# A change to a kernel

A Trainium2 kernel in raw Bass. Each change is traced through the code before it is run; then its result is given, and at the end why.

## The inputs

From the reference program:

~~~python
kernel_name = 'mk_gnn_resnorm_d2_gnn_r8_2a0757'
~~~

The reference program's inputs, by name, type and shape:

~~~text
x: float32 [12500, 128]
src: int32 [200000]
dst: int32 [200000]
edge_attr_128: float32 [200000, 128]
L0_gnn_W_l: float32 [128, 128]
L0_gnn_W_r: float32 [128, 128]
L0_gnn_att: float32 [4, 32]
L0_gnn_bias: float32 [128]
L0_gnn_ln_gamma: float32 [128]
L0_gnn_ln_beta: float32 [128]
L1_gnn_W1: float32 [128, 128]
L1_gnn_b1: float32 [128]
L1_gnn_W2: float32 [128, 128]
L1_gnn_b2: float32 [128]
~~~

## The kernel

This version passes the check below. Parts that the changes do not touch are left out, as marked.

~~~python
from contextlib import ExitStack
import concourse.bass as bass
from concourse import mybir
F32 = mybir.dt.float32
I32 = mybir.dt.int32
ALU = mybir.AluOpType
ACT = mybir.ActivationFunctionType
AX = mybir.AxisListType
P = 128
D = 128
H = 4
C = D // H
T = 8
G = P * T
U = 4
UP = 10
R = 5
HC = C + 1
WC = H * HC + H
NA = 48
DW = D + H
PITCH = 144
BIG = 2.0 ** 112
GAT_SLOPE, MLP_SLOPE, EPS = 0.2, 0.01, 1e-5
SOFT_LINKS = 5
EXTRA = 0
LAST = 2
# ... lines 28 to 36 stand in the diff
    def __init__(self, j, c, u=U, share=None):
        self.j, self.c, self.u, self.share = j, c, u, share
    def __add__(self, n):
        return Group(self.j, self.c + n, self.u, self.share)
    def times(self, a, b=0):
        return a * self.c + b if self.j is None else self.j * (self.u * a) + (a * self.c + b)
    def use(self, a, b, ring=U):
        at = a * (self.c // ring) + b
        return at if self.j is None else self.j * (a * (self.u // ring)) + at
    def at_least(self, n):
        return self.j is not None or self.c >= n
def node_loop(eng, pairs, stages):
    def steps(j, numbers):
        for c in numbers:
            for stage, lag in stages:
                if j is not None or 0 <= c - lag < pairs:
                    stage(Group(j, c - lag, UP))
    steps(None, range(UP))
    with eng.Fori(0, pairs // UP - 1) as j:
        steps(j, range(UP, 2 * UP))
    steps(None, range(pairs, pairs + max(lag for _, lag in stages)))
def sweep(eng, groups, step, ends=None, layer=0, back=1):
    def part(tag, j, first, steps, lo, n):
        regs = []
        if ends is not None:
            regs = [eng.alloc_register(f"ends{layer}_{tag}_{k}") for k in range(2 * n)]
            eng.load(regs, ends[0:1, bass.ds(2 * first if j is None else j * (2 * U), 2 * n)])
        for c in steps:
            step(Group(j, c), lambda g: (regs[2 * (g.c - lo)], regs[2 * (g.c - lo) + 1]))
    part("head", None, 0, range(back), 0, max(2, back))
    with eng.Fori(0, groups // U - 1) as j:
        part("body", j, 0, range(back, U + back), 0, U + max(2, back))
    base = groups - U
    part("tail", None, base, range(base + back, groups + back), base, U)
def walk(eng, tag, groups, step, back, extra=0, wants=(), stops=()):
    loops = (groups - back) // U
    pool = []
    def part(j, steps, last, share=None):
        held, used = [], 0
        for table, width, lag, limit in wants:
            lo, hi = max(steps[0] - lag, 0), min(last - lag, limit)
            n = max(hi - lo, 0) * width
            while len(pool) < used + n:
                pool.append(eng.alloc_register(f"{tag}_{len(pool)}"))
            regs, used = pool[used:used + n], used + n
            if n:
                eng.load(regs, table[0:1, bass.ds(lo * width if j is None else j * (U * width) + lo * width, n)])
            held.append((lo, width, regs))
        def near(k, g):
            lo, width, regs = held[k]
            return regs[(g.c - lo) * width:(g.c - lo + 1) * width]
        for c in steps:
            step(Group(j, c, share=share), near)
    part(None, range(back), back)
    for share, (lo, hi) in enumerate(zip((0, *stops), (*stops, loops))):
        with eng.Fori(lo, hi) as j:
            part(j, range(back, back + U), back + U, share)
    part(None, range(back + U * loops, groups + extra + back), groups + extra + back)
def further_windows(eng, n, span, body):
    eng.reg_mov(n, 1)
    with eng.While(lambda: eng.snap(n) <= eng.snap(span[1])):
        body()
        eng.reg_add(n, n, 1)
def wait_alone(eng, waits, sem, value):
    eng.wait_ge(sem, value)
    eng.sem_inc(waits, 1)
class Chain:
    def __init__(self, eng, sem):
        self.eng, self.sem, self.base, self.n = eng, sem, 0, 0
    def at(self, base, n=0):
        self.base, self.n = base, n
    def mark(self, ins):
        self.n += 1
        ins.then_inc(self.sem, 1)
    def link(self, ins):
        self.mark(ins)
        self.eng.wait_ge(self.sem, self.base + self.n)
def build(nc, a, out, edges, groups, blocks):
    nodes, real = blocks * P, REAL
    pairs = blocks // 2
    assert groups % U == 0 and groups > U and pairs % UP == 0 and pairs > UP
    assert nodes - 2 * UP * P <= real <= nodes - SPAN
    assert edges % T == 0 and 0 < groups * G - edges < G
    last_edges = edges - (groups - 1) * G
    tiles_of_last = -(-last_edges // P)
    def tiles(g):
        return tiles_of_last if g.j is None and g.c == groups - 1 else T
    ctx = ExitStack()
    with ctx:
        def sb(name, shape, dt=F32):
            return ctx.enter_context(nc.sbuf_tensor(name, shape, dt))
        def pb(name, shape):
            return ctx.enter_context(nc.psum_tensor(name, shape, F32))
        xl_table = nc.dram_tensor("xl_table", (nodes, DW), F32, kind="Internal").ap()
        xr_table = nc.dram_tensor("xr_table", (nodes + P, D), F32, kind="Internal").ap()
        sums_table = nc.dram_tensor("sums_table", (nodes + P, WC), F32, kind="Internal").ap()
        e_table = nc.dram_tensor("e_table", (nodes, H), F32, kind="Internal").ap()
# ... lines 134 to 140 stand in the diff
        stage = nc.dram_tensor("stage", (fetched, STAGED), F32, kind="Internal").ap()
        rows = [sb(f"rows{s}", [P, T, PITCH]) for s in range(U)]
        ident = sb("ident", [P, P])
        iota_i = sb("iota_i", [P, P], I32)
        node_row = sb("node_row", [P, P])
        ids_i = sb("ids_i", [P, blocks], I32)
        node_id = sb("node_id", [P, blocks])
        w_lr = sb("w_lr", [P, 2 * D + H])
        w1, w2 = sb("w1", [P, D]), sb("w2", [P, D])
        att = sb("att", [P, D])
        att_col = sb("att_col", [P, 1])
        att_heads = sb("att_heads", [P, NA])
        first_row = sb("first_row", [1, P])
        bias, gamma, beta, b2 = (sb(n, [P, D]) for n in ("bias", "gamma", "beta", "b2"))
        b1 = sb("b1", [P, 1])
        warm = sb("warm", [P, 1])
        one = sb("one", [P, 1])
        zero = sb("zero", [P, 1])
        eps = sb("eps", [P, 1])
        ends_i = sb("ends_i", [1, 2 * groups], I32)
        firsts = sb("firsts", [P, groups])
        first_f = sb("first_f", [1, groups])
        ones = sb("ones", [1, P])
        spans = sb("spans", [1, 2 * groups], I32)
        starts = sb("starts", [1, groups + EXTRA + 2], I32)
        spots = groups // U + LAST
        homes = sb("homes", [1, spots + 2], I32)
        xr = sb("xr", [P, blocks + 1, D])
        sums = sb("sums", [P, blocks, WC])
        e_self = sb("e_self", [P, blocks, H])
        src_idx = [sb(f"src_idx{s}", [P, T], I32) for s in range(U)]
        dst_near = [sb(f"dst_near{s}", [P, T + 2], I32) for s in range(U)]
        dst_row = [sb(f"dst_row{s}", [P, G + T], I32) for s in range(U)]
        xr_win = [sb(f"xr_win{s}", [P, D]) for s in range(U)]
        xr_more = sb("xr_more", [P, D])
        node_of = [sb(f"node_of{s}", [P, G]) for s in range(2)]
        edge_of = [sb(f"edge_of{s}", [P, T, P]) for s in range(2)]
        relu_h = [sb(f"relu_h{s}", [P, T, D]) for s in range(2)]
# ... lines 179 to 213 left out
        def S(name):
            if name not in sems:
                sems[name] = nc.alloc_semaphore(name)
            return sems[name]
# ... lines 218 to 227 left out
        xr_rows = xr_table[0:nodes, :].rearrange("(q p b) d -> p q (b d)", b=2, p=P)
        sums_blocks = sums_table[0:nodes, :].rearrange("(j q p b) k -> j p q b k", q=UP, b=2, p=P)
        def slots(t, width=D):
            flat = t[:, 0:G].bitcast(F32) if t in dst_row else \
                t[:, :, :].rearrange("p t d -> p (t d)") if len(t.shape) == 3 else t[:, :]
            return [flat[:, k:k + 2 * width].rearrange("p (b d) -> p b d", b=2)
                    for k in range(0, G - 2 * width + 1, 2 * width)]
# ... lines 235 to 249 left out
        with nc.Block() as block:
            @block.sync
            def _(sp):
                for t, n in ((w_lr[:, 0:D], "W_l"), (w_lr[:, DW:DW + D], "W_r")):
                    sp.dma_start(t, a[n]).then_inc(S("products_in"), 16)
                def load(q):
                    if q.at_least(2 * R):
                        sp.wait_ge(S("x_taken"), q.times(1, 1 - 2 * R))
                    s = q.c % (2 * R)
                    sp.dma_start(ring_x[s], x_pair[q.times(1)]).then_inc(S(f"x_in{s}"), 16)
                def store(q):
# ... lines 261 to 263 left out
                    if s == R - 1:
                        sp.wait_ge(S("xr_ready"), q.times(1, 1))
                        sp.dma_start(xr_rows[:, bass.ds(q.times(1, 1 - R), R), :], xr_of[:, bass.ds(q.times(1, 1 - R), R), :])\
                          .then_inc(S("xr_out"), 16)
                for g in range(AHEAD):
                    sp.dma_start(src_idx[g][:, :], bass.AP(a["src"].tensor, g * G, [[T, P], [1, T]]))\
                      .then_inc(S(f"src_in0{g}"), 16)
                node_loop(sp, pairs, [(load, 0), (store, 7)])
            @block.gpsimd
            def _(pool):
# ... lines 274 to 286 left out
            def _(pe):
                pe.wait_ge(S("ident_ready"), 1)
                def across(q):
                    pe.wait_ge(S(f"x_in{q.c % (2 * R)}"), q.use(16, 16, 2 * R))
                    if q.at_least(2):
# ... lines 292 to 296 left out
                def product(q):
                    pe.wait_ge(S("xT_ready"), q.times(1, 1))
                    if not q.at_least(1):
                        pe.wait_ge(S("products_in"), 32)
                        pe.wait_ge(S("linear_ready"), 1)
                    if q.at_least(2):
# ... lines 303 to 312 left out
            def _(act):
# ... lines 314 to 318 left out
                ends = a["dst"][1:1 + groups * G].rearrange("(o g e) -> o g e", o=1, e=G)
                end_of = ends_i[:, :].rearrange("o (g k) -> o g k", k=2)
                with nc.allow_non_contiguous_dma(reason="one number of each group"):
                    act.dma_start(end_of[:, :, 0:1], ends[:, :, 0:1]).then_inc(S("ends_in"), 16)
                    act.dma_start(end_of[:, 0:groups - 1, 1:2], ends[:, 0:groups - 1, G - 1:G]).then_inc(S("ends_in"), 16)
# ... lines 324 to 326 left out
                act.dma_start(xr_table[nodes:nodes + P, :], win[:, 0:D]).then_inc(S("pad_out"), 16)
                for first in range(real, nodes, P):
                    n = min(P, nodes - first)
                    act.dma_start(x1_table[first:first + n, :], win[0:n, 0:D]).then_inc(S("pad_out"), 16)
# ... lines 331 to 335 left out
                def copy_out(q):
                    s = q.c % R
                    act.wait_ge(S("lr_ready"), q.times(1, 1))
                    if q.at_least(R):
# ... lines 340 to 346 left out
                act.wait_ge(S("pad_out"), 16 + 16 * -(-(nodes - real) // P))
            @block.vector
            def _(v):
# ... lines 350 to 383 left out
                passed, limits, step_on = (prod[:, :, :].rearrange("p t d -> p (t d)")[0:1, k:k + groups + EXTRA] for k in (0, 256, 512))
# ... lines 385 to 389 left out
                v.tensor_scalar(starts[:, 1:groups + EXTRA], passed[:, 0:groups + EXTRA - 1], -float(nodes - P), -1.0,
                                ALU.max, ALU.mult)
                rest = starts[:, groups + EXTRA + 1:groups + EXTRA + 2]
                link(v.tensor_scalar(rest, passed[:, groups + EXTRA - 1:groups + EXTRA], float(real + P - 1), None, ALU.add))
                link(v.tensor_scalar(rest, rest, 7, None, ALU.arith_shift_right))
                link(v.tensor_scalar(starts[:, groups + EXTRA:groups + EXTRA + 1], passed[:, groups + EXTRA - 1:groups + EXTRA],
# ... lines 396 to 402 left out
                v.tensor_scalar(homes[:, 1:spots], passed[:, 0:spots - 1], -float(nodes - SPAN), -1.0, ALU.max, ALU.mult)
# ... lines 404 to 438 left out
        def piece(k, at, width=2 * D):
            return msets[:, k, at:at + width]
# ... lines 441 to 449 left out
        def at_rows(table, eng, start, width):
            at = eng.snap(start, min_val=0, max_val=nodes - SPAN)
            return bass.AP(table.tensor, at * width, [[2 * width, P], [1, 2 * width]])
        def load_rows(eng, start, k, landed):
            for at, table, width in ((at_x, a["x"], D), (at_xl, xl_table, DW), (at_pair + 2 * H, e_table, H)):
                eng.dma_start(piece(k, at, 2 * width), at_rows(table, eng, start, width)).then_inc(S(landed), 16)
        def stats_at(k0, k1):
            return msets[:, k0:k1, at_stat:at_stat + 24].rearrange("p f (b s) -> p f b s", b=2)
        def merge_phase(g):
            return 0 if not g.at_least(1) else (g.c - 1) % U + 1
# ... lines 460 to 464 left out
        def left_over(eng, tag, body, left, size, span=None):
            n, n16 = eng.alloc_register(f"{tag}_n"), eng.alloc_register(f"{tag}_n16")
            if span is None:
                span = [eng.alloc_register(f"{tag}_start"), eng.alloc_register(f"{tag}_count")]
                eng.load(span, left)
            eng.reg_mov(n16, 16)
            def one_window():
                body(span[0], lambda: eng.snap(n, min_val=1, max_val=1 << 20), lambda: eng.snap(n16, min_val=1, max_val=1 << 20))
# ... lines 473 to 475 left out
        def add_up(pe, bank, parts):
            for k, part in enumerate(parts):
# ... lines 478 to 559 left out
        def load_group(sp, g):
            s, n = g.c % U, tiles(g)
            sp.wait_ge(S("dst_taken0"), g.times(1, 1))
            sp.dma_start(dst_near[s][:, 0:n + 2], bass.AP(a["dst"].tensor, g.times(G), [[n, P], [1, n + 2]]))\
              .then_inc(S(f"near_in0{s}"), 16)
            sp.dma_start(dst_row[s][:, 0:n * P + 2], bass.AP(a["dst"].tensor, g.times(G), [[0, P], [1, n * P + 2]]))\
              .then_inc(S(f"row_in0{s}"), 16)
        def load_sources(sp, g):
            s, n = g.c % U, tiles(g)
            sp.wait_ge(S("src_taken0"), g.times(1, 2))
            sp.dma_start(src_idx[s][:, 0:n], bass.AP(a["src"].tensor, g.times(G), [[n, P], [1, n]]))\
              .then_inc(S(f"src_in0{s}"), 16)
        with nc.Block() as block:
            @block.sync
            def _(sp):
                base, n, n_more, home = (sp.alloc_register(r) for r in ("sp_base", "sp_n", "sp_n_more", "sp_home"))
                sp.reg_mov(n_more, 0)
                def window(first):
                    rows_at = sp.snap(first, min_val=0, max_val=nodes - 1)
                    return bass.AP(xr_table.tensor, rows_at * D, [[D, P], [1, D]])
                def step(g, near):
                    if g.j is None and g.c >= groups:
                        return
                    if merge_phase(g) == 3:
                        m = merge_of(g)
                        sp.load([home], homes[0:1, bass.ds(m.times(1), 1)])
# ... lines 586 to 591 left out
                    if not g.at_least(1):
# ... lines 593 to 595 left out
                    def further():
                        sp.reg_add(base, base, P)
                        sp.reg_add(n_more, n_more, 1)
                        wait_alone(sp, sp_waits, S("xr_more_used"), sp.snap(n_more, min_val=1, max_val=1 << 20))
                        sp.dma_start(xr_more[:, :], window(base)).then_inc(S("xr_more_in"), 16)
                    further_windows(sp, n, span, further)
                    if not (g.j is None and g.c + AHEAD >= groups):
                        load_sources(sp, g + AHEAD)
                sweep(sp, groups, step, spans)
                last_homes = [sp.alloc_register(f"sp_home{k}") for k in range(LAST)]
                sp.load(last_homes, homes[0:1, spots - LAST:spots])
                for k in range(LAST):
                    load_rows(sp, last_homes[k], 1 + k, "last_rows_in")
                for s in range(BACK):
                    sp.wait_ge(S(f"rows_free0{s}"), groups // U + 1)
                    sp.dma_start(src_idx[s][:, :], bass.AP(a["src"].tensor, s * G, [[T, P], [1, T]]))\
                      .then_inc(S(f"src_in1{s}"), 16)
            @block.gpsimd
            def _(pool):
                tables_stored(pool, ("xl",))
                def gather(s, n):
                    for t in range(n):
                        pool.indirect_dma_start(rows[s][:, t, 0:DW], None, xl_table[:, :],
                                                bass.IndirectOffsetOnAxis(ap=src_idx[s][:, t:t + 1], axis=0))\
# ... lines 620 to 630 left out
            def _(pe):
                n, n_hide, n_in, n_sum, n_win = (pe.alloc_register(r) for r in
# ... lines 633 to 635 left out
                count = lambda r: pe.snap(r, min_val=1, max_val=1 << 20)
# ... lines 637 to 640 left out
                def sources(g):
                    s, h = g.c % U, ph[0]
                    wait_alone(pe, pe_waits, S(f"gathered0{s}"), g.use(16 * T, 16 * tiles(g)))
                    if g.at_least(1):
# ... lines 645 to 667 left out
                def attend(g):
                    if g.at_least(1):
# ... lines 670 to 680 left out
                def sum_up(g, span):
# ... lines 682 to 698 left out
                    if not (g.j is None and g.c + 2 >= groups):
# ... lines 700 to 712 left out
                for _ in range(24):
                    pe.matmul(pA[0][:, 0:P], ident[:, :], ident[:, :], start=True, stop=True)
                pe.matmul(pA[1][:, 256:512], ident[:, :], w_lr[:, 0:256], start=True, stop=True)
                def step(g, near):
                    more = not (g.j is None and g.c >= groups)
                    beyond = not (g.j is None and g.c + 1 >= groups)
                    if not g.at_least(1):
# ... lines 720 to 739 left out
                    if g.at_least(1):
# ... lines 741 to 743 left out
                    if not g.at_least(1):
                        turn_pens(g + 1).then_inc(S("first_turned"), 1)
                    if g.at_least(1):
# ... lines 747 to 749 left out
                sweep(pe, groups, step, spans)
            @block.scalar
            def _(act):
                n, n_win, n_out, node = (act.alloc_register(r) for r in ("act_n", "act_n_win", "act_n_out", "act_node"))
                act.reg_mov(n_win, 0)
                act.reg_mov(n_out, 0)
                count = lambda r: act.snap(r, min_val=1, max_val=1 << 20)
                home = act.alloc_register("act_home")
                act.sem_inc(S("x1_out"), 16)
                act.load([home], homes[0:1, 0:1])
# ... lines 760 to 769 left out
                def next_home(m):
                    act.load([home], homes[0:1, bass.ds(m.times(1, 1), 1)])
# ... lines 772 to 783 left out
                zeros = bass.AP(sums_table.tensor, 0, [[WC, P], [P * WC, blocks + 1], [1, WC]])
                act.dma_start(zeros, win[:, :].unsqueeze(1).to_broadcast([P, blocks + 1, WC]))\
                   .then_inc(S("win_out"), 16)
                def relu(g):
                    for half, k in enumerate(range(0, tiles(g), 4)):
# ... lines 789 to 795 left out
                def keep(g, span, between):
                    def visit(k):
# ... lines 798 to 802 left out
                        if k == 0 and not (g.j is None and g.c + 2 >= groups):
# ... lines 804 to 807 left out
                        at = act.snap(node, min_val=0, max_val=nodes - 1)
                        act.dma_start(bass.AP(sums_table.tensor, at * WC, [[WC, P], [1, WC]]), win[:, :])\
# ... lines 810 to 827 left out
                def distance(g):
# ... lines 829 to 831 left out
                    if g.at_least(2):
# ... lines 833 to 840 left out
                def step(g, near):
                    later = not (g.j is None and g.c + 2 >= groups)
                    if not g.at_least(1):
                        for first in (g, g + 1):
                            enlarge(first)
                            distance(first)
                            node_one_hot(first)
# ... lines 848 to 854 left out
                    if not (g.j is None and g.c + 1 >= groups):
# ... lines 856 to 858 left out
                    def exp_now():
                        if not (g.j is None and g.c >= groups):
# ... lines 861 to 867 left out
                    if g.at_least(1):
# ... lines 869 to 879 left out
                sweep(act, groups, step, spans)
                last_homes = act_last[:] = [act.alloc_register(f"act_home{k}") for k in range(LAST)]
                act.load(last_homes, homes[0:1, spots - LAST:spots])
# ... lines 883 to 887 left out
            def _(v):
                n, n_hide, n_hide_link, n_sum, n_sum_link = (v.alloc_register(r) for r in (
# ... lines 890 to 892 left out
                count = lambda r: v.snap(r, min_val=1, max_val=1 << 20)
# ... lines 894 to 905 left out
                def further_one_hots(g, span):
                    s = g.c % U
                    first, to = first_node[:, s:s + 1], tiles(g) * P
                    ids = dst_row[s][:, 1:1 + to].rearrange("n (p t) -> n p t", t=tiles(g))
                    def further():
# ... lines 911 to 913 left out
                        v.tensor_scalar(first, first, float(P), None, ALU.add).then_inc(S("more_chain"), 1)
                        v.wait_ge(S("more_chain"), count(n_hide))
                        v.tensor_scalar(in_tiles(node_more, tiles(g)), ids, first, None, ALU.is_equal).then_inc(S("node_more_made"), 1)
# ... lines 917 to 919 left out
                    v.tensor_tensor(last_node[:, s:s + 1], first, dst_row[s][:, to:to + 1], ALU.is_equal)
# ... lines 921 to 932 left out
                def maxima(g):
                    soft.at(g.times(SOFT_LINKS))
# ... lines 935 to 950 left out
                def carry(g):
                    if g.at_least(1):
# ... lines 953 to 1003 left out
                def merge_in(m, k0, k1):
                    merging.at(m.times(7))
# ... lines 1006 to 1008 left out
                def merge_weigh(m, k0, k1):
                    merging.at(m.times(7), 3)
# ... lines 1011 to 1026 left out
                def clear_neighbours(m):
                    n = (blocks + 1) * P - m.c * clear if m.j is None else clear
                    v.tensor_copy(neigh_t[:, bass.ds(m.times(clear), min(n, clear))], zero[:, :].to_broadcast([P, min(n, clear)]))
                def step(g, near):
                    last = g + -1
                    more = not (g.j is None and g.c >= groups)
                    if not g.at_least(1):
# ... lines 1034 to 1039 left out
                    if not (g.j is None and g.c + 1 >= groups):
                        further_one_hots(g + 1, near(g + 1))
                    if g.at_least(1):
# ... lines 1043 to 1045 left out
                    if not (g.j is None and g.c + 2 >= groups):
                        first_of(g + 2)
                    if g.at_least(1):
                        edge_one_hot(last, near(last))
                    if not (g.j is None and g.c + 1 >= groups):
# ... lines 1051 to 1071 left out
                sweep(v, groups, step, spans)
# ... lines 1073 to 1077 left out
        end_phase("last_rows_in", "last_sums_in", "x1_out", *[f"src_in1{s}" for s in range(BACK)])
        def of_last(at):
            return msets[:, 1:1 + LAST, at:at + 2 * D]
# ... lines 1081 to 1084 left out
        def row_of(k, at, b):
            return in_two(piece(k, at))[:, b, :]
        with nc.Block() as block:
            @block.tensor
            def _(pe):
# ... lines 1090 to 1096 left out
            def _(act):
                span = [act.alloc_register(f"act0l_{n}") for n in ("start", "count")]
                act.load(span, homes[:, spots:spots + 2])
# ... lines 1100 to 1108 left out
                n64 = act.alloc_register("act_n64")
                act.reg_mov(n64, 64)
                def rest_scales(start, n, n16):
                    load_rows(act, start, 0, "rest_rows_in")
                    load_sums(act, start, 0, "rest_rows_in")
                    wait_alone(act, act_waits, S("rest_rows_in"), act.snap(n64, min_val=64, max_val=1 << 20))
# ... lines 1115 to 1129 left out
            def _(v):
# ... lines 1131 to 1168 left out
                        links[0] += 1
                        ins.then_inc(S(f"rest_link{links[0]}"), 1)
                        wait_alone(v, v_waits, S(f"rest_link{links[0]}"), n())
                    wait_alone(v, v_waits, S("rest_ready"), n())
                    link(weights_in(v, 0, 1, link))
                    v.sem_inc(S("rest_exp_in"), 1)
                    wait_alone(v, v_waits, S("rest_exp"), n())
                    weights_out(v, 0, 1, link)
                    weighted(v, 0).then_inc(S("rest_agg"), 1)
                    wait_alone(v, v_waits, S("rest_added"), n())
                    statistics(v, 0, sum_bank[0], "rest_a", n())
                    refine(v, 0, 1, "rest_a", n()).then_inc(S("rest_a_offset"), 1)
                    wait_alone(v, v_waits, S("rest_a_normed"), n())
                    by_gamma(v, 0).then_inc(S("rest_gamma"), 1)
                    wait_alone(v, v_waits, S("rest_residual"), n())
                    statistics(v, 0, out_of_bank[0], "rest_b", n())
                    refine(v, 0, 1, "rest_b", n()).then_inc(S("rest_b_offset"), 1)
                left_over(v, "v0l", rest_steps, homes[:, spots:spots + 2], SPAN)
        stat = [sb(f"stat{s}", [P, 2, 12]) for s in range(R)]
        rooms = room
        dst_all = rooms[:, groups * T:2 * groups * T].bitcast(I32).rearrange("p (g t) -> p g t", t=T)
        rel_all = rooms[:, 2 * groups * T:3 * groups * T].rearrange("p (g t) -> p g t", t=T)
        by_tile = [t[:, :].rearrange("p (t n) -> p t n", t=T) for t in node_of]
        edge_buf = [edge_of[0][:, :, :], edge_of[1][:, :, :], by_tile[0], by_tile[1]]
        edge_more, rel_more = prod[:, :, :], dst_rel[:, :]
        attr = [dst_row[s][:, 0:G].bitcast(F32).rearrange("p (t d) -> p t d", t=T) for s in range(U)]
        banks = [t[:, 0:P] for t in (pA[0], pA[1], pT1, pT2)]
        more_bank, row_bank = ph[0][:, 0, :], ph[1][:, 0, :]
        across_bank, z_bank, out_bank = ph[0][:, 1, :], ph[0][:, T // 2, :], ph[1][:, T // 2, :]
        x1_slot = [relu_h[1][:, t, :] for t in range(U)]
        hT_slot, h_slot = [relu_h[1][:, t, :] for t in (4, 5)], [relu_h[1][:, t, :] for t in (6, 7)]
        out_slot = [relu_h[0][:, t, :] for t in range(2)]
        whole, over = divmod(last_edges, tiles_of_last)
        shares_of_last = [(p, n, w) for p, n, w in ((0, whole - whole % 16, tiles_of_last),
                                                    (whole - whole % 16, whole % 16, tiles_of_last), (whole, 1, over)) if n * w]
        windows = groups + EXTRA
        left = starts[:, windows:windows + 2]
# ... lines 1206 to 1213 stand in the diff
        with nc.Block() as block:
            @block.sync
            def _(sp):
                sp.dma_start(dst_all[:, 0:groups - 1, :], bass.AP(a["dst"].tensor, 1, [[T, P], [G, groups - 1], [1, T]]))\
                  .then_inc(S("dsts_in"), 16)
# ... lines 1219 to 1240 stand in the diff
                def load(g):
                    s, n = g.c % U, tiles(g)
                    sp.wait_ge(S("neigh_summed"), g.times(1, 1))
                    if g.at_least(BACK):
                        sp.dma_start(src_idx[s][:, 0:n], bass.AP(a["src"].tensor, g.times(G), [[n, P], [1, n]]))\
                          .then_inc(S(f"src_in1{s}"), 16)
                    for p, parts, w in [(0, P, T)] if n == T else shares_of_last:
                        src = bass.AP(a["edge_attr"].tensor, g.times(G * D, p * n * D), [[n * D, parts], [1, w * D]])
                        sp.dma_start(attr[s][p:p + parts, 0:w, :].rearrange("p t d -> p (t d)"), src).then_inc(S(f"attr_in{s}"), 16)
                def load_window(k, start):
                    wait_alone(sp, sp_waits, S("x1_used"), k.times(1, 1))
                    sp.dma_start(x1_slot[k.c % U], rows_of(start)).then_inc(S(f"x1_in{k.c % U}"), 16)
                def step(g, near):
                    if in_range(g, groups):
# ... lines 1255 to 1266 stand in the diff
                left_over(sp, "sp1l", load_left, left, P)
            @block.gpsimd
            def _(pool):
                def gather(s, tiles_here):
                    for t in tiles_here:
                        pool.indirect_dma_start(rows[s][:, t, 0:D], None, x1_table[:, :],
                                                bass.IndirectOffsetOnAxis(ap=src_idx[s][:, t:t + 1], axis=0))\
                            .then_inc(S(f"gathered1{s}"), 16)
                def bring_staged(share, g):
                    first, stop, (_, lo, hi) = shares[share]
                    s, n = g % U, hi - lo
                    pool.wait_ge(S("neigh_summed"), g + 1)
                    for i in range(4):
                        pool.wait_ge(S(f"staged{share}{i}"), 16 * (stop - first) * FETCH * U // 4)
                    pool.dma_start(rows[s][:, lo:hi, 0:D],
                                   bass.AP(stage.tensor, first * FETCH * U * STAGED, [[n * STAGED, P], [STAGED, n], [1, D]]))\
                        .then_inc(S(f"gathered1{s}"), 16 * n)
# ... lines 1284 to 1297 stand in the diff
                    at = g // U + 1
                with pool.Fori(at, groups // U - 1) as j:
                    turn(j)
                for s in range(U):
                    wait_alone(pool, pool_waits, S(f"src_in1{s}"), 16 * (groups // U))
                    gather(s, range(tiles(Group(None, groups - U + s))))
            @block.tensor
            def _(pe):
                n, n_sum = pe.alloc_register("pe1_n"), pe.alloc_register("pe1_n_sum")
                pe.reg_mov(n_sum, 0)
                pe.sem_inc(S("neigh_summed"), U)
                def visit(bank, s, one_hot, n):
                    for k, m in enumerate((attr[s], rows[s][:, :, 0:D])):
                        for t in range(n):
                            ins = pe.matmul(bank, m[:, t, :], one_hot[:, t, :], start=(k == 0 and t == 0),
                                            stop=(k == 1 and t == n - 1))
                    return ins
                pe.sem_inc(S("x1_used"), U)
                pe.sem_inc(S("z_made"), 2)
                def sum_group(g, span):
                    s = g.c % U
                    def further():
                        pe.reg_add(n_sum, n_sum, 1)
                        pe.wait_ge(S("again_made"), pe.snap(n_sum, min_val=1, max_val=1 << 20))
                        visit(more_bank, s, edge_more, tiles(g)).then_inc(S("again_summed"), 1)
                    wait_alone(pe, pe_waits, S(f"attr_in{s}"), g.use(16, 16 if tiles(g) == T else 16 * len(shares_of_last)))
                    wait_alone(pe, pe_waits, S(f"gathered1{s}"), g.use(16 * T, 16 * tiles(g)))
                    further_windows(pe, n, span, further)
                    pe.wait_ge(S("added"), g.times(1, 1))
                    pe.wait_ge(S("edge_made"), g.times(1, 1))
                    visit(banks[s], s, edge_buf[s], tiles(g)).then_inc(S("neigh_summed"), 1)
                def product_down(h, x1):
                    pe.matmul(out_bank, ident[:, :], x1, start=True, stop=False)
                    pe.matmul(out_bank, ident[:, :], b2[:, :], start=False, stop=False)
                    return pe.matmul(out_bank, h, w2[:, :], start=False, stop=True)
                def across(k):
                    s = k.c % U
                    pe.wait_ge(S(f"x1_in{s}"), k.use(16, 16))
                    pe.wait_ge(S("hT_made"), k.times(1, 1))
                    pe.transpose(across_bank, x1_slot[s], ident[:, :]).then_inc(S("x1_across"), 1)
                def up(k):
                    pe.wait_ge(S("hT_made"), k.times(1, 2))
                    pe.wait_ge(S("act_made"), k.times(1, 1))
                    pe.matmul(z_bank, w1[:, :], hT_slot[k.c % 2], start=True, stop=True).then_inc(S("z_made"), 1)
                def down(k):
                    pe.wait_ge(S("act_made"), k.times(1, 2))
                    pe.wait_ge(S("normed"), k.times(1, 1))
                    product_down(h_slot[k.c % 2], x1_slot[k.c % U]).then_inc(S("x1_used"), 1)
                def step(g, near):
                    for stage, lag in ((across, 0), (up, 1), (down, 2)):
                        if in_range(g + -lag, windows):
                            stage(g + -lag)
                    if in_range(g, groups):
                        sum_group(g, near(0, g))
                walk(pe, "pe1", groups, step, BACK, EXTRA, [(spans, 2, 0, groups)])
                def products_left(start, n, n16):
                    wait_alone(pe, pe_waits, S("left_in"), n16())
                    pe.transpose(across_bank, x1_slot[0], ident[:, :]).then_inc(S("left_across"), 1)
                    wait_alone(pe, pe_waits, S("left_hT"), n())
                    pe.matmul(z_bank, w1[:, :], hT_slot[0], start=True, stop=True).then_inc(S("left_z"), 1)
                    wait_alone(pe, pe_waits, S("left_act"), n())
                    product_down(h_slot[0], x1_slot[0]).then_inc(S("left_sum"), 1)
                left_over(pe, "pe1l", products_left, left, P)
            @block.scalar
# ... lines 1362 to 1367 stand in the diff
                def bias_to(of, ready):
                    act.activation(of, z_bank, ACT.Identity, bias=b1[:, 0:1])
                    act.activation(z_bank, z_bank, ACT.Identity, bias=b1[:, 0:1]).then_inc(S(ready), 1)
                def root(st, ready):
                    act.activation(st[:, 8:9], st[:, 7:8], ACT.Sqrt, bias=eps[:, 0:1]).then_inc(S(ready), 1)
                def scale(of, st, ready):
                    act.activation(of, out_bank, ACT.Identity, bias=st[:, 10:11], scale=st[:, 9:10]).then_inc(S(ready), 1)
                def add_b1(k):
                    act.wait_ge(S("z_made"), k.times(1, 3))
                    act.wait_ge(S("x1_used"), k.times(1, 3))
                    bias_to(h_slot[k.c % 2], "z_biased")
                def finish(k, start):
                    st = stat[k.c % 2][:, 0, :]
                    act.wait_ge(S("f_var"), k.times(1, 1))
                    root(st, "f_std")
                    act.wait_ge(S("rows_out"), k.times(16, 16))
                    act.wait_ge(S("f_offset"), k.times(1, 1))
                    scale(out_slot[k.c % 2], st, "normed")
                    wait_alone(act, act_waits, S("normed"), k.times(1, 2))
                    wait_alone(act, act_waits, S("rows_out"), k.times(16, 32))
                    act.dma_start(out_rows(start), out_slot[k.c % 2]).then_inc(S("rows_out"), 16)
                def step(g, near):
                    if in_range(g, windows):
# ... lines 1391 to 1397 stand in the diff
                    st = stat[0][:, 0, :]
                    wait_alone(act, act_waits, S("left_z"), n())
                    bias_to(h_slot[0], "left_zb")
                    wait_alone(act, act_waits, S("left_var"), n())
                    root(st, "left_std")
                    wait_alone(act, act_waits, S("left_offset"), n())
                    scale(out_slot[0], st, "left_normed")
                    wait_alone(act, act_waits, S("left_normed"), n())
                    act.dma_start(out_rows(start), out_slot[0]).then_inc(S("left_out"), 16)
                    wait_alone(act, act_waits, S("left_out"), n16())
                    act.sem_inc(S("left_done"), 1)
                left_over(act, "act1l", finish_left, left, P)
            @block.vector
            def _(v):
                n, at, n_sum = (v.alloc_register(r) for r in ("v1_n", "v1_at", "v1_n_sum"))
                v.reg_mov(n_sum, 0)
                count = lambda: v.snap(n_sum, min_val=1, max_val=1 << 20)
                v.sem_inc(S("added"), U)
                v.sem_inc(S("hT_made"), 1)
                v.sem_inc(S("act_made"), 1)
                v.tensor_copy(row_bank, node_row[:, :])
                v.wait_ge(S("dsts_in"), 32)
                v.tensor_tensor(rel_all[:, 0:groups - 1, :], dst_all[:, 0:groups - 1, :],
                                firsts[:, 0:groups - 1].unsqueeze(2).to_broadcast([P, groups - 1, T]), ALU.subtract)
                v.tensor_tensor(rel_all[:, groups - 1, 0:tiles_of_last], dst_all[:, groups - 1, 0:tiles_of_last],
                                firsts[:, groups - 1:groups].to_broadcast([P, tiles_of_last]), ALU.subtract).then_inc(S("rel_made"), 1)
                v.wait_ge(S("rel_made"), 1)
                def nodes_from(first):
                    return neigh_t[:, bass.ds(v.snap(first, min_val=0, max_val=nodes - 1), P)]
                def one_hot(of, rel, n):
                    return v.tensor_tensor(of[:, 0:n, :], rel[:, 0:n].unsqueeze(2).to_broadcast([P, n, P]),
                                           row_bank.unsqueeze(1).to_broadcast([P, n, P]), ALU.is_equal)
                def rel_of(g):
                    return rel_all[:, bass.ds(g.times(1), 1), :].rearrange("p g t -> p (g t)")
                def mark(g):
                    v.wait_ge(S("neigh_summed"), g.times(1, 1))
                    one_hot(edge_buf[g.c % U], rel_of(g), tiles(g)).then_inc(S("edge_made"), 1)
                def mark_further(g, span):
                    def further():
                        v.reg_add(n_sum, n_sum, 1)
                        v.reg_add(at, at, P)
# ... lines 1439 to 1442 left out
                        v.tensor_tensor(nodes_from(at), nodes_from(at), more_bank, ALU.add).then_inc(S("more_added"), 1)
# ... lines 1444 to 1446 left out
                    v.reg_mov(at, span[0])
# ... lines 1448 to 1477 left out
                def step(g, near):
                    if in_range(g, groups):
                        mark(g)
                    if in_range(g + -2, windows):
                        leaky(g + -2)
                    if in_range(g + -3, windows):
# ... lines 1484 to 1487 left out
                    if in_range(g + -1, windows):
# ... lines 1489 to 1491 left out
                walk(v, "v1", groups, step, BACK, EXTRA, [(spans, 2, 0, groups), (spans, 2, LAG, groups), (starts, 1, 1, windows)])
# ... lines 1493 to 1508 left out
def kernel(**inputs):
# ... lines 1510 to 1513 left out
    src, dst = np.asarray(inputs["src"]), np.asarray(inputs["dst"])
    n, edges = x.shape[0], src.shape[0]
    blocks = -(-(n + 1) // (2 * UP * P)) * 2 * UP
    groups = -(-edges // (U * G)) * U
    spare = groups * G - edges
    arrays = {
        "x": np.concatenate([x, np.zeros((blocks * P - n, D), x.dtype)]),
        "src": np.concatenate([src, np.zeros(spare, src.dtype)]),
# ... lines 1522 to 1537 left out
~~~

## The check

Each version is built for the chip and then run in the instruction-level simulator with its race detector on. The run must end, and the outputs must be finite and agree with the reference within bounds. A version can fail by a data race, a semaphore race, a deadlock, NaN or inf, wrong values, a read of memory that it has not written, or a refusal by the build. The simulator fills memory that was never written with NaN and refuses most reads of bytes that still belong to an earlier tile.

## Change 1, to the kernel above

~~~diff
--- before.py
+++ after.py
@@ -28,9 +28,9 @@
 REAL = 12500
 SPAN = 2 * P
 LAG = 1
-FETCH = 8
+FETCH = 6
 STAGED = 131
-BY_SP = ((132, 0, 8), (184, 5, 8))
+BY_ACT = ((184, 0, 8),)
 BACK = 3
 AHEAD = 1
 class Group:
@@ -134,7 +134,7 @@
         x1_all = nc.dram_tensor("x1_table", (nodes + 1, D), F32, kind="Internal").ap()
         x1_table = x1_all[0:nodes, :]
         stops = []
-        for g, lo, hi in BY_SP:
+        for g, lo, hi in BY_ACT:
             stops.append((stops[-1] if stops else 0) + -(-P * (hi - lo) // (FETCH * U)))
             assert BACK + U * stops[-1] <= g < groups - U
         fetched = FETCH * U * stops[-1]
@@ -1206,8 +1206,8 @@
         after_sets = 3 * groups * T + (1 + LAST) * SET
         assert after_sets + fetched <= blocks * WC
         fetch_idx = room[0:1, after_sets:after_sets + fetched].bitcast(I32)
-        tiles_of_sp = {g: (lo, hi) for g, lo, hi in BY_SP}
-        shares = list(zip((0, *stops), stops, BY_SP))
+        tiles_of_act = {g: (lo, hi) for g, lo, hi in BY_ACT}
+        shares = list(zip((0, *stops), stops, BY_ACT))
         idx_loads = sum(1 + (P * (hi - lo) < FETCH * U * (b - a_)) for a_, b, (_, lo, hi) in shares)
         def in_range(g, n):
             return g.j is not None or 0 <= g.c < n
@@ -1219,22 +1219,6 @@
                 sp.dma_start(dst_all[:, groups - 1, 0:tiles_of_last],
                              bass.AP(a["dst"].tensor, 1 + (groups - 1) * G, [[tiles_of_last, P], [1, tiles_of_last]]))\
                   .then_inc(S("dsts_in"), 16)
-                fetch_regs = [sp.alloc_register(f"sp_fetch{i}") for i in range(FETCH)]
-                def load_fetch_idx():
-                    for first, stop, (g, lo, hi) in shares:
-                        at, n, end = first * FETCH * U, P * (hi - lo), stop * FETCH * U
-                        sp.dma_start(fetch_idx[:, at:at + n].rearrange("o (p t) -> o p t", t=hi - lo),
-                                     bass.AP(a["src"].tensor, g * G + lo, [[G, 1], [T, P], [1, hi - lo]])).then_inc(S("fetch_idx_in"), 16)
-                        if at + n < end:
-                            sp.dma_start(fetch_idx[:, at + n:end], bass.AP(a["src"].tensor, 0, [[G, 1], [1, end - at - n]]))\
-                              .then_inc(S("fetch_idx_in"), 16)
-                def fetch_rows(g):
-                    at = FETCH * BACK
-                    sp.load(fetch_regs, fetch_idx[0:1, bass.ds(g.times(FETCH, -at), FETCH)])
-                    for i in range(FETCH):
-                        row = sp.snap(fetch_regs[i], min_val=0, max_val=nodes - 1)
-                        sp.dma_start(bass.AP(stage.tensor, g.times(FETCH * STAGED, (i - at) * STAGED), [[STAGED, 1], [1, STAGED]]),
-                                     bass.AP(x1_all.tensor, row * D, [[D, 1], [1, STAGED]])).then_inc(S(f"staged{g.share}{i % 4}"), 16)
                 def rows_of(start):
                     at = sp.snap(start, min_val=0, max_val=nodes - P)
                     return bass.AP(x1_table.tensor, at * D, [[D, P], [1, D]])
@@ -1255,12 +1239,7 @@
                         load(g)
                     if in_range(g + -2, windows):
                         load_window(g + -2, near(0, g + -2)[0])
-                    if g.j is None and g.c == BACK - 1:
-                        load_fetch_idx()
-                    if g.share is not None and g.share < len(BY_SP):
-                        sp.wait_ge(S("fetch_idx_in"), 16 * idx_loads)
-                        fetch_rows(g)
-                walk(sp, "sp1", groups, step, BACK, EXTRA, [(starts, 1, 2, windows)], stops)
+                walk(sp, "sp1", groups, step, BACK, EXTRA, [(starts, 1, 2, windows)])
                 def load_left(start, n, n16):
                     wait_alone(sp, sp_waits, S("left_done"), n())
                     sp.dma_start(x1_slot[0], rows_of(start)).then_inc(S("left_in"), 16)
@@ -1284,14 +1263,14 @@
                 def turn(j, share=None):
                     for s in range(U):
                         wait_alone(pool, pool_waits, S(f"src_in1{s}"), j * 16 + 16)
-                        g, lo, hi = BY_SP[share] if share is not None else (None, 0, 0)
+                        g, lo, hi = BY_ACT[share] if share is not None else (None, 0, 0)
                         if g is None or g % U != s:
                             gather(s, range(T))
                         else:
                             gather(s, [t for t in range(T) if not lo <= t < hi])
                             bring_staged(share, g)
                 at = 0
-                for share, (g, _, _) in enumerate(BY_SP):
+                for share, (g, _, _) in enumerate(BY_ACT):
                     with pool.Fori(at, g // U) as j:
                         turn(j)
                     turn(g // U, share)
@@ -1362,6 +1341,22 @@
             def _(act):
                 act.sem_inc(S("normed"), 1)
                 act.sem_inc(S("rows_out"), 32)
+                fetch_regs = [act.alloc_register(f"act_fetch{i}") for i in range(FETCH)]
+                def load_fetch_idx():
+                    for first, stop, (g, lo, hi) in shares:
+                        at, n, end = first * FETCH * U, P * (hi - lo), stop * FETCH * U
+                        act.dma_start(fetch_idx[:, at:at + n].rearrange("o (p t) -> o p t", t=hi - lo),
+                                     bass.AP(a["src"].tensor, g * G + lo, [[G, 1], [T, P], [1, hi - lo]])).then_inc(S("fetch_idx_in"), 16)
+                        if at + n < end:
+                            act.dma_start(fetch_idx[:, at + n:end], bass.AP(a["src"].tensor, 0, [[G, 1], [1, end - at - n]]))\
+                              .then_inc(S("fetch_idx_in"), 16)
+                def fetch_rows(g):
+                    at = FETCH
+                    act.load(fetch_regs, fetch_idx[0:1, bass.ds(g.times(FETCH, -at), FETCH)])
+                    for i in range(FETCH):
+                        row = act.snap(fetch_regs[i], min_val=0, max_val=nodes - 1)
+                        act.dma_start(bass.AP(stage.tensor, g.times(FETCH * STAGED, (i - at) * STAGED), [[STAGED, 1], [1, STAGED]]),
+                                     bass.AP(x1_all.tensor, row * D, [[D, 1], [1, STAGED]])).then_inc(S(f"staged{g.share}{i % 4}"), 16)
                 def out_rows(start):
                     at = act.snap(start, min_val=0, max_val=nodes - P)
                     return bass.AP(out.tensor, at * D, [[D, P], [1, D]])
@@ -1391,7 +1386,12 @@
                         add_b1(g)
                     if in_range(g + -1, windows):
                         finish(g + -1, near(0, g + -1)[0])
-                walk(act, "act1", groups, step, 1, EXTRA, [(starts, 1, 1, windows)])
+                    if not g.at_least(1):
+                        load_fetch_idx()
+                    if g.share is not None and g.share < len(BY_ACT):
+                        act.wait_ge(S("fetch_idx_in"), 16 * idx_loads)
+                        fetch_rows(g)
+                walk(act, "act1", groups, step, 1, EXTRA, [(starts, 1, 1, windows)], stops)
                 wait_alone(act, act_waits, S("rows_out"), 16 * windows + 32)
                 act.sem_inc(S("left_done"), 1)
                 def finish_left(start, n, n16):
~~~

### Trace

1. The diff, in order.
 - Constants: `FETCH` 8 → 6. `BY_SP` with two shares becomes `BY_ACT = ((184, 0, 8),)`.
 - `stops`: computed from the new tuple, along with `fetched` and the size of DRAM `stage`.
 - `tiles_of_act`, `shares`, `idx_loads`: rebuilt from the new tuple.
 - Sync block: loses `fetch_regs`, `load_fetch_idx`, `fetch_rows`, their calls and `stops` in its `walk`.
 - Pool: `turn` and its enclosing loop read `BY_ACT`. `bring_staged` is untouched.
 - Scalar block: gains `fetch_regs`, `load_fetch_idx` and `fetch_rows`. It touches `fetch_idx`, `stage`, `x1_all`, semaphores `fetch_idx_in` and `staged{share}{i % 4}`, and its `walk` takes `stops`.

2. Numbers of the plan. `-(-P * (hi - lo) // (FETCH * U))` is ceil(1024 / 24) = 43, so `stops = [43]`. The assert reads 3 + 172 = 175 <= 184, which holds. Its right half, 184 < groups - 4, held with the same 184 before. `fetched` = 6·4·43 = 1032, against 8·4·(32 + 12) = 1408 before, so the `after_sets + fetched <= blocks * WC` assert is easier to meet. `shares` = [(0, 43, (184, 0, 8))].

3. Index load. `at` = 0, `n` = 1024, `end` = 1032. The first DMA fills 0..1023 in the order p·8 + t. Since 1024 < 1032, a second one fills the last 8. Does `idx_loads` agree? It is 1 + (1024 < 6·4·43) = 2, so the wait is 32, the full total of both DMAs. `if not g.at_least(1)` is true only for the static step c = 0, so the load is issued once. The wait stands before `fetch_rows`. Closed by `act.wait_ge(S("fetch_idx_in"), 16 * idx_loads)`.

4. Trips of the Activation walk. `back` is 1, so body steps have c = 1..4. `zip((0, 43), (43, loops))` gives share 0 for j = 0..42 and share 1 after. Share 1 fails `g.share < len(BY_ACT)`. The static head and tail have share None.
 - First trip, j = 0, c = 1: `g.times(6, -6)` = 0, indices 0..5.
 - Middle trip, j = 20, c = 3: 480 + 18 - 6 = 492..497.
 - Last trip, j = 42, c = 4: 1008 + 24 - 6 = 1026..1031.
 
 All 1032 are covered once. Is `at = FETCH` wrong beside the old `FETCH * BACK`? The old walk began at c = 3 and this one at c = 1, so the offset fits.

5. Row bounds. `row` is at most nodes - 1, and a 131-element read from row·128 ends at nodes·128 + 3, inside `x1_all`'s nodes + 1 rows. The stage destination has step 131 and 1032 rows. Only 128 of the 131 columns are read back, `[1, D]`. No out-of-bounds access.

6. Is `x1_all` complete before Activation reads it? `end_phase(..., "x1_out", ...)` stands between the two blocks before this one, and its body is left out. The fetches stay in the same block as before and begin only with c = 1. Nothing printed shows a hazard here.

7. Pool side. The loop runs `Fori(0, 46)`, then `turn(46, 0)`. Since 184 % 4 = 0, slot s = 0 takes the special path. `gather(0, [])` issues nothing, since tiles 0..7 are all staged. `bring_staged` moves n = 8 tiles and adds 16·8 = 128 to `gathered10`, what eight gathers would add. The slot itself is guarded by `neigh_summed` >= 185. Then comes the staged wait.

8. Staged semaphores, the count. Increment: `.then_inc(S(f"staged{g.share}{i % 4}"), 16)` for i in range(6). The values of i % 4 are 0, 1, 2, 3, 0, 1. Each step therefore adds 32 to `staged00` and `staged01` but only 16 to `staged02` and `staged03`. The share has 43·4 = 172 steps. Totals:
 - `staged00`, `staged01`: 172·32 = 5504.
 - `staged02`, `staged03`: 172·16 = 2752.
 
 Wait: `16 * (stop - first) * FETCH * U // 4` = 16·43·6·4 // 4 = 4128, for each i in range(4).

9. Does the old constant confirm the reading? With FETCH = 8, i % 4 hits each value twice, so 32 per step. Share 0 had 32·4 = 128 steps, giving 4096, and the wait was 16·32·8·4 // 4 = 4096, exact on all four. The formula holds only when FETCH is a multiple of 4, and 6 is not.

10. Consequence for `staged02`. It stops at 2752 and the wait asks for 4128. Could anything else raise it? The only increment in the printed lines is in `fetch_rows`, and share 1 issues none. Pool stays in `bring_staged` for group 184, slot 0. It never issues that DMA, so `gathered10` lacks its increments. Tensor's `wait_alone(pe, pe_waits, S(f"gathered1{s}"), ...)` for group 184 never passes. `neigh_summed` stops, then `sp`'s `load`. This happens on every schedule.

11. Consequence for `staged00`. It is waited at 4128 out of 5504. The fetch DMAs have no wait between them on this semaphore. Per the Trainium skill's DMA page, completion is not FIFO per issuing engine, and an intermediate value does not tell which bytes have landed. So different sets of completions can meet this wait, a semaphore race in principle. It stands one instruction before the stuck wait on `staged02`. Whether the detector reports it there depends on how it judges a wait below the total. It gives no wrong data here, since Pool stops before the read of `stage`.

12. Rest of the move. Could Activation itself stall earlier? `finish` waits on `normed` and `rows_out`, which the fetches do not touch. The removal on `sp` leaves no wait there without its increment, since `fetch_idx_in` is now both raised and awaited by Activation. `fetch_regs` are six registers where `sp` held eight. No fault found.

13. Weighing. The unreachable wait, 2752 against 4128 on `staged02` and `staged03`, is certain. The mid-count wait on `staged00` is a rival that could be named as a semaphore race first. The forecast is a hang at Pool's staged wait for group 184.

Verdict before the run: it deadlocks (chance of passing: 2 in 100).

### Result

The version failed with a semaphore race.

~~~text
SemaphoreRace: Pool (I-5375) waits for semaphore $179 staged00 >= 4128, which can be met by Activation (I-6295) (incremented it to 16), Activation (I-6339) (incremented it to 32), Activation (I-6395) (incremented it to 48), Activation (I-6439) (incremented it to 64), Activation (I-6493) (incremented it to 80), Activation (I-6537) (incremented it to 96), Activation (I-6591) (incremented it to 112), Activation (I-6635) (incremented it to 128), Activation (I-6295) (incremented it to 144), Activation (I-6339) (incremented it to 160), Activation (I-6395) (incremented it to 176), Activation (I-6439) (incremented it to 192), Activation (I-6493) (incremented it to 208), Activation (I-6537) (incremented it to 224), Activation (I-6591) (incremented it to 240), Activation (I-6635) (incremented it to 256), Activation (I-6295) (incremented it to 272), Activation (I-6339) (incremented it to 288), Acti
~~~

## Trying a fix

Steps 8 and 11 found it: Pool's `staged00 >= 4128` stands below the 5504 that Activation adds, so different completions can meet it. The printed list is cut. A repair can give each semaphore its own full total, 5504 or 2752, in `bring_staged`, leaving `FETCH` at 6.

~~~diff
--- before.py
+++ after.py
@@ -1257,5 +1257,5 @@
                     pool.wait_ge(S("neigh_summed"), g + 1)
                     for i in range(4):
-                        pool.wait_ge(S(f"staged{share}{i}"), 16 * (stop - first) * FETCH * U // 4)
+                        pool.wait_ge(S(f"staged{share}{i}"), 16 * (stop - first) * U * len(range(i, FETCH, 4)))
                     pool.dma_start(rows[s][:, lo:hi, 0:D],
                                    bass.AP(stage.tensor, first * FETCH * U * STAGED, [[n * STAGED, P], [STAGED, n], [1, D]]))\
~~~

`len(range(i, FETCH, 4))` is 2, 2, 1, 1, so the waits become 5504, 5504, 2752 and 2752, exactly all increments over 172 steps. No increment is left uncounted and none is missing. Activation's fetches reach step 172, before group 184, so no circular wait appears. The remaining risk is a fault later in the run that this early stop hid, likely small, since the transfers themselves were only moved. Chance of passing: 88 in 100.

The patched version passed the check.

The pass confirms that the starved waits of step 10 are gone as well as the reported race. The patch cures both: each wait asks for its semaphore's full total, and Activation still fetches six rows per step. The `.then_inc` in `fetch_rows` could be balanced instead. The patched version was not run on a chip. The forecast's "the transfers themselves were only moved" is false: two shares became one, and six rows are fetched per step instead of eight.

## Why change 1 failed

For a wait for at least a count on a semaphore that only DMAs raise, an uncounted increment is safe only if it is ordered after the wait or after the increments that were counted. The fetches on `staged00` have neither order: no printed wait between them is for a fetch's completion, and the Trainium skill's page on DMA states that completion is not FIFO per issuing engine. Before the change the wait asked for every increment, so none was left uncounted.

The second fault has the opposite rule: a wait above all that its semaphore can receive never passes.

A chip would be harmed too (not run): `staged02` and `staged03` stop at 2752, so Pool would wait for ever at 4128. The early pass on `staged00` alone would corrupt nothing, since Pool never reaches the read of `stage`.

The trace in hindsight. The forecast was wrong, though the cause was found. Steps 8 to 10 have the arithmetic right, and step 11 describes the reported fault. Step 13 then ranked the hang first because it is certain on every schedule.

Step 13 did not use the order of the waits, which step 11 had touched on. `for i in range(4)` makes Pool meet `staged00` before `staged02`. The over-supplied semaphore is judged there, while the starved one is reached only two waits later. Step 11 also called it "one instruction before the stuck wait"; `staged01`, over-supplied in the same way, stands between, so it is two. It further left open how the detector judges a wait below the total, although the check lists a semaphore race among the failures, and step 11 had itself called this wait one in principle.

The second fault, the unreachable 4128 on `staged02` and `staged03`, is absent from the patched version, whose waits on those two ask for 2752.

To carry over. When a constant that sets how many DMAs share a ring of semaphores changes, recount each semaphore's total by residue against its wait: a wait below the total is a semaphore race unless the increments that it does not count are ordered after it or after those that it counts, and a wait above the total is a hang. Where both occur, look at which wait the engine meets first: here that one was reported.
